# Linear cross-attention with residual, then a quantised SwiGLU feed-forward with residual

A Trainium2 kernel in raw Bass, and a series of changes to it. Each change is traced through the code, then its result is given.

The first phase runs sixteen batches through a software pipeline: `mixer` calls `mixer_turn` on each engine, and turn number `p * XS + k` works on several batches at different stages (layer statistics, exponentials, key-value product, residual, second normalisation, transpose). Beside it, the first gate and up weights are dequantised in four column slices into `wgu`. The transposed tokens are kept as a high part `xh` and a remainder `xl`, which `products` multiplies with split weights while later weight items are decoded two slots at a time. Scratch tensors `early1` and `early2` serve the first phase in space that `R1` and `R2` use for tokens and weights. Engines are ordered by counting semaphores, some of which VectorE credits at the start so that waits on items 0 and 1 are already met.

## The inputs

The reference program's inputs, by name, type and shape:

~~~text
x: float32 [16, 128, 1024]
ctx_4096: float32 [16, 128, 1024]
L0_ffn_gate_codes: int32 [2752, 1024]
L0_ffn_gate_scales: float32 [2752, 16]
L0_ffn_up_codes: int32 [2752, 1024]
L0_ffn_up_scales: float32 [2752, 16]
L0_ffn_down_codes: int32 [1024, 2752]
L0_ffn_down_scales: float32 [1024, 43]
~~~

## The kernel

This version passes the check below. Parts that the changes do not touch are left out, as marked.

~~~python
from contextlib import ExitStack
import concourse.bass as bass
from concourse import mybir
F32 = mybir.dt.float32
F32R = mybir.dt.float32r
I32 = mybir.dt.int32
BF16 = mybir.dt.bfloat16
ALU = mybir.AluOpType
ACT = mybir.ActivationFunctionType
AX = mybir.AxisListType
P = 128
HEADS = 8
BLOCK = 64
EPS = 1e-5
WIDE = 512
XS = 4
LR = 4
LINES = [(0.30380716919898987, 1.1266502141952515), (0.1301555633544922, 0.12570476531982422),
         (0.09966795146465302, 0.014562471769750118), (0.09105003625154495, 0.0),
         (0.08134990185499191, -0.0017696022987365723), (0.09180294722318649, -0.02929653413593769),
         (0.12190717458724976, -0.16882604360580444), (0.2770431637763977, -1.2163453102111816)]
CENTRE = 7.0
class Batch:
    def __init__(self, p, j):
        self.n = p * XS + j
        self.xslot, self.xround = j % XS, p + j // XS
        self.slot, self.round = j % 2, p * (XS // 2) + j // 2
class Steps:
    def __init__(self, sem):
        self.sem, self.base, self.local = sem, 0, 0
    def mark(self, ins):
        ins.then_inc(self.sem, 1)
        self.local += 1
        return self.base + self.local
    def enter(self, p, per, first=0):
        start = self.base + self.local - first * per
        self.base, self.local, self.start, self.per = p * per + start, 0, start, per
    def leave(self, end):
        assert self.local == self.per, (self.local, self.per)
        self.base, self.local = self.start + end * self.per, 0
def wait(eng, sem, value):
    if not (isinstance(value, int) and value <= 0):
        eng.wait_ge(sem, value)
def xattn_ffn(nc, x, ctx, gu_codes, gu_scales, d_codes, d_scales, out):
    B, C, N = x.shape
    T = B * C
    GU = gu_codes.shape[0]
    KT = d_codes.shape[0]
    HT = N // P
    TB = T // WIDE
    TT = T // P
    HALF = P // 2
    QT = WIDE // P
    FULL = KT - 1
    ITEM = HT * P
    assert C == P and ITEM == N and GU == 2 * FULL + 1 and N == 2 * WIDE and T == TB * WIDE
    assert QT == XS and B % XS == 0 and B >= 2 * XS and FULL % 2 == 1 and TB == 4
    NI = GU + KT
    x1_dram = nc.dram_tensor("x1_scratch", (B, P, N), F32).ap()
    wd_dram = nc.dram_tensor("wd_scratch", (KT, P, N), F32).ap()
    inter_dram = nc.dram_tensor("inter_scratch", (TT, P, KT, P), F32).ap()
    with ExitStack() as st:
        def sb(name, shape, dt):
            return st.enter_context(nc.sbuf_tensor(name, shape, dt))
        def sem(name):
            return st.enter_context(nc.semaphore(name))
        with nc.sbuf_tensor("early1", [P, 2 * HT * T], F32) as early1, nc.sbuf_tensor("early2", [P, 8 * ITEM], F32) as early2:
# ... lines 68 to 70 left out
        F = sb("F", [P, 15 * N], F32)
# ... lines 72 to 86 left out
        nmr = sb("nmr", [P, 1], F32)
        nmr2 = sb("nmr2", [P, 1], F32)
        nkmax = sb("nkmax", [P, 1], F32)
        ksum = sb("ksum", [P, 1], F32)
        rksum = [sb(f"rksum{s}", [P, 1], F32) for s in range(2)]
        rden = sb("rden", [P, HT * HEADS], F32)
        kvs = sb("kvs", [P, P], F32)
        banks = [st.enter_context(nc.psum_tensor(f"bank{i}", [P, 2, WIDE], F32)) for i in range(4)]
        xh, xl = [R1[:, :].rearrange("p (b q t n) -> p b q t n", b=TB, q=2, t=HT)[:, :, q] for q in range(2)]
        wgu = R2[:, :].rearrange("p (s q g n) -> p s q g n", s=2, q=2, g=2)
        def f(i, n=1):
            return F[:, i * N:(i + n) * N]
        codes = [f(0).bitcast(I32), f(1).bitcast(I32)]
        scales = [f(2), f(3)]
        code7 = [f(4).bitcast(BF16)[:, s * N:(s + 1) * N] for s in range(2)]
        lines = [f(5 + i) for i in range(LR)]
        low, high = f(9), f(10)
        w = [f(11), f(12)]
        silu = [F[:, 13 * N + s * WIDE:13 * N + (s + 1) * WIDE] for s in range(2)]
        inter = [F[:, 14 * N + s * WIDE:14 * N + (s + 1) * WIDE] for s in range(2)]
        xs, cs = [f(13), f(9), f(0), f(12)], [f(14), f(1)]
        x1 = [f(2), f(3)]
        expq = [f(4), f(11)]
        expk, expkT, ctxT, rdenw, x2 = f(5), f(6), f(7), f(8), f(10)
        pCtxT, pAttn, pX2T = [banks[i][:, :, :].rearrange("p a n -> p (a n)") for i in (0, 2, 3)]
        pRdenT, pExpkT = pAttn, pCtxT
        pDen = banks[1][:, 0, 0:HT * HEADS]
        pKV = banks[1][:, 1, 0:P]
        SLICES = B // XS
        SL = N // SLICES
        assert 4 * N <= 2 * HT * WIDE and 7 * 2 * SL + SL <= 4 * ITEM
        at0 = 3 * 2 * HT * WIDE
        fcodes = early1[:, at0:at0 + 2 * N].bitcast(I32).rearrange("p (i n) -> p i n", i=2)
        fscales = early1[:, at0 + 2 * N:at0 + 4 * N].rearrange("p (i n) -> p i n", i=2)
        small = [early2[:, 4 * ITEM + i * 2 * SL:4 * ITEM + (i + 1) * 2 * SL].rearrange("p (i n) -> p i n", i=2) for i in range(7)]
        flines, flow, fhigh, fw = small[0:LR], small[LR], small[LR + 1], small[LR + 2]
        fcode7 = early2[:, 4 * ITEM + 14 * SL:4 * ITEM + 15 * SL].bitcast(BF16).rearrange("p (i n) -> p i n", i=2)
        HW = KT * WIDE
        IT = KT * P
        wdh, wdl = [R1[:, 0:2 * HW].rearrange("p (k q n) -> p k q n", k=KT, q=2)[:, :, q] for q in range(2)]
        WB = 2 * HT * WIDE // (2 * WIDE)
        ih = [R2[:, 0:IT], R1[:, 2 * HW:2 * HW + IT]]
        il = [R1[:, 2 * HW + IT:2 * HW + 2 * IT], R1[:, 2 * HW + 2 * IT:2 * HW + 3 * IT]]
        FS = 15
        rest = [IT, IT + WIDE, 5 * ITEM, 5 * ITEM + WIDE, 7 * ITEM, 7 * ITEM + WIDE, 4 * ITEM]
        stage = [F[:, k * WIDE:(k + 1) * WIDE] for k in range(FS)] + \
# ... lines 133 to 139 left out
        GROUPS = [(0, 4), (4, 8), (8, 12), (12, FS), (FS, FS + 2), (FS + 2, FS + 4), (FS + 4, FS + 6), (FS + 6, KT)]
# ... lines 141 to 145 left out
        mv_ready, rstd_ready, nmr_ready = sem("mv_ready"), sem("rstd_ready"), sem("nmr_ready")
        mv2_ready, rstd2_ready, nmr2_ready = sem("mv2_ready"), sem("rstd2_ready"), sem("nmr2_ready")
        kmax_ready, expq_ready, expk_ready = sem("kmax_ready"), sem("expq_ready"), sem("expk_ready")
        ctx_turned, ctxT_ready = sem("ctx_turned"), sem("ctxT_ready")
        expk_turned, expkT_ready = sem("expk_turned"), sem("expkT_ready")
        den_done, rden_ready, rdenw_ready = sem("den_done"), sem("rden_ready"), sem("rdenw_ready")
        rksum_ready, rden_turned = sem("rksum_ready"), sem("rden_turned")
        kv_done, kvs_ready, softq_ready = sem("kv_done"), sem("kvs_ready"), sem("softq_ready")
        attn_done, x1_ready, x2_ready = sem("attn_done"), sem("x1_ready"), sem("x2_ready")
        x2_turned, xh_ready, xl_ready = sem("x2_turned"), sem("xh_ready"), sem("xl_ready")
        fcodes_in, fscales_in, fcode7_ready = sem("fcodes_in"), sem("fscales_in"), sem("fcode7_ready")
        fline_ready, fmerged, fsum_ready = sem("fline_ready"), sem("fmerged"), sem("fsum_ready")
        fw_ready, fwh_ready, fwl_ready = sem("fw_ready"), sem("fwh_ready"), sem("fwl_ready")
        codes_in = [sem(f"codes_in{s}") for s in range(2)]
        scales_in = [sem(f"scales_in{s}") for s in range(2)]
        code7_ready, line_ready, lines_merged = sem("code7_ready"), sem("line_ready"), sem("lines_merged")
        w_ready, wh_ready, wl_ready = sem("w_ready"), sem("wh_ready"), sem("wl_ready")
        wd_stored = [sem(f"wd_stored{s}") for s in range(2)]
        gate_done, up_done, silu_ready = sem("gate_done"), sem("up_done"), sem("silu_ready")
# ... lines 165 to 178 left out
        NCONST = 3
        LOOPS = B // XS - 1
        PAIRS = FULL // 2
        TILES = 2 * TT
        def batch(p, k, d):
            if isinstance(p, int) and not 0 <= p * XS + k - d < B:
                return None
            return Batch(p, k - d)
        def mixer(engine, turn, stages):
            for k in range(XS):
                turn(0, k)
            with engine.Fori(0, LOOPS) as p:
                for k in range(XS, 2 * XS):
                    turn(p, k)
            for k in range(XS, XS + stages - 1):
                turn(LOOPS, k)
        def tokens_of(v, b):
            cols = slice(b.xslot * P, (b.xslot + 1) * P)
            if isinstance(b.n, int):
                return v[:, b.xround, :, cols]
            return v[:, bass.ds(b.xround, 1), :, cols].rearrange("p o t n -> p (o t) n")
        def slice_at(p, k):
            g = p + k // XS
            return (None if isinstance(g, int) and g >= SLICES else g), k % XS
        def columns(v, g):
            return v[:, :, g * SL:(g + 1) * SL] if isinstance(g, int) else v[:, :, bass.ds(g * SL, SL)]
# ... lines 205 to 207 left out
            def load_codes(slot, src):
                sp.dma_start(codes[slot], src).then_inc(codes_in[slot], 16)
            def load_scales(slot, src):
                sp.dma_start(scales[slot], src.unsqueeze(1).to_broadcast([2, BLOCK, ITEM])).then_inc(scales_in[slot], 16)
            def at(a, i):
                return a[i] if isinstance(i, int) else a[bass.ds(i, 1)].rearrange("o p n -> (o p) n")
            def load_item(n, slot, cod, scl, i):
                wait(sp, code7_ready, n - 1)
                load_codes(slot, at(cod, i))
                wait(sp, w_ready, n - 1)
                load_scales(slot, at(scl, i))
            def load_x(b):
                sp.dma_start(xs[b.xslot], at(x, b.n)).then_inc(x_in[b.xslot], 16)
            def load_ctx(b):
                sp.dma_start(cs[b.slot], at(ctx, b.n)).then_inc(ctx_in[b.slot], 16)
            def mixer_turn(p, k):
                b, old = batch(p, k, 0), batch(p, k, XS)
                if old:
                    sp.wait_ge(x1_ready, old.n + 1)
                if b and batch(p, k, 2):
                    load_x(b)
                    sp.wait_ge(ctx_turned, b.n - 1)
                    sp.wait_ge(expk_ready, b.n - 1)
                    load_ctx(b)
                if old:
                    sp.dma_start(at(x1_dram, old.n), x1[old.slot]).then_inc(x1_free[old.slot], 16)
# ... lines 234 to 252 left out
            def store_block(c, tb, rows=None):
                s = tb % 2
                sp.wait_ge(blocks_done, c * TB + tb + 1 + TB)
                if rows is None:
                    dst = inter_dram[tb * QT:(tb + 1) * QT, :, bass.ds(c, 1), :].rearrange("q p o n -> p (q o) n")
                    sp.dma_start(dst, inter[s].rearrange("p (q n) -> p q n", q=QT)).then_inc(inter_stored[s], 16)
                    return
                for a in range(2):
                    dst = inter_dram[tb * QT:(tb + 1) * QT, a * HALF:(a + 1) * HALF, c, :].rearrange("q p n -> p q n")
                    sp.dma_start(dst, inter[s][0:HALF, :].rearrange("p (q n) -> p q n", q=QT)).then_inc(inter_stored[s], 16)
            def store_wd(c, par):
                sp.wait_ge(w_ready, c * 3 + 3)
                sp.dma_start(at(wd_dram, c), w[par]).then_inc(wd_stored[par], 16)
# ... lines 266 to 277 left out
            def load_stage(half, g):
                a, b = GROUPS[g]
                src = wd_dram[a:b, :, half * WIDE:(half + 1) * WIDE].rearrange("k p n -> p k n")
                if a < FS:
                    dst = F[:, a * WIDE:b * WIDE].rearrange("p (k n) -> p k n", n=WIDE)
                else:
                    r = rest[a - FS]
                    dst = R2[:, r:r + (b - a) * WIDE].bitcast(F32).rearrange("p (k n) -> p k n", n=WIDE)
                sp.dma_start(dst, src).then_inc(stage_in[g], 16)
            def load_tile(t, slot, half, cols=(0, KT)):
                g = t + half * TT
                wait(sp, il_ready, g - 1)
                a, b = cols
                dst = it[slot][:, a * P:b * P].rearrange("p (k n) -> p k n", n=P)
                src = inter_dram[t] if isinstance(t, int) else \
                    inter_dram[bass.ds(t, 1)].rearrange("o p k n -> (o p) k n")
                sp.dma_start(dst, src[:, a:b, :]).then_inc(inter_in[slot], 16)
# ... lines 295 to 330 left out
            def load_x1(t, slot, half):
                sp.dma_start(xo[slot], at(x1_dram, t)[:, half * WIDE:(half + 1) * WIDE]).then_inc(x1_in[slot], 16)
            def store_y(t, slot, half):
                sp.wait_ge(y_ready, t + half * TT + 1)
                sp.dma_start(at(out, t)[:, half * WIDE:(half + 1) * WIDE], yo[slot]).then_inc(y_stored[slot], 16)
            def tile_pair(q, half):
                for s in range(2):
                    t = q * 2 + s
                    load_tile(t, s, half)
                    store_y(t - 2, s, half)
                    load_x1(t, s, half)
# ... lines 342 to 358 left out
        def _(pool):
            own = Steps(pool_step)
            m = [own.mark(nc.gpsimd.memset(a, v)) for a, v in
                 ((ident[:, :], 0.0), (headmask[:, :], 1.0), (headsel[:, :], 1.0), (halfneg[:, :], -0.5), (one[:, :], 1.0), (eps[:, :], EPS))]
            pool.wait_ge(pool_step, m[-1])
            nc.gpsimd.affine_select(out=ident[:, :], in_=ident[:, :], compare_op=ALU.not_equal, fill=1.0, base=0,
                                    pattern=[[-1, P]], channel_multiplier=1).then_inc(consts_ready, 1)
            D = P // HEADS
            for a, cols in ((headmask[:, :].rearrange("p (h d) -> p h d", h=HEADS), D), (headsel[:, :].unsqueeze(2), 1)):
                k = own.mark(nc.gpsimd.affine_select(out=a, in_=a, compare_op=ALU.is_ge, fill=0.0, base=0,
                                                     pattern=[[-D, HEADS], [0, cols]], channel_multiplier=1))
                pool.wait_ge(pool_step, k)
                nc.gpsimd.affine_select(out=a, in_=a, compare_op=ALU.is_ge, fill=0.0, base=D - 1,
                                        pattern=[[D, HEADS], [0, cols]], channel_multiplier=-1).then_inc(consts_ready, 1)
            def inverse_root(mv_ready, n, dst, mid, src, mid_ready, ready):
                pool.wait_ge(mv_ready, n + 1)
                nc.gpsimd.tensor_tensor(mid, src, eps[:, :], ALU.add).then_inc(mid_ready, 1)
                pool.wait_ge(mid_ready, n + 1)
                nc.gpsimd.tensor_tensor(dst, mid, halfneg[:, :], ALU.pow).then_inc(ready, 1)
            def mixer_turn(p, k):
                a, b, c = batch(p, k, 0), batch(p, k, 3), batch(p, k, 1)
                g, j = slice_at(p, k)
                if a:
                    wait(pool, expq_ready, a.n)
                    inverse_root(mv_ready, a.n, rstd[:, :], veps[:, :], mv[:, 1:2], veps_ready, rstd_ready)
                if g is not None and j == XS - 1:
                    pool.wait_ge(fmerged, g * 6 + 6)
                    wait(pool, fwh_ready, g)
                    nc.gpsimd.tensor_tensor(fw, fhigh, flow, ALU.add).then_inc(fsum_ready, 1)
                if b:
                    wait(pool, x2_ready, b.n)
                    inverse_root(mv2_ready, b.n, rstd2[:, :], veps2[:, :], mv2[:, 1:2], veps2_ready, rstd2_ready)
                if g is not None and j == XS - 1:
                    pool.wait_ge(fscales_in, 32)
                    pool.wait_ge(fsum_ready, g + 1)
                    nc.gpsimd.tensor_tensor(fw, fw, columns(fscales, g), ALU.mult).then_inc(fw_ready, 1)
                if j == 0 and not (isinstance(p, int) and p * XS + k == 0):
                    h = p + k // XS - 1
                    pool.wait_ge(fwh_ready, h + 1)
                    nc.gpsimd.tensor_tensor(columns(wgu[:, 0, 1], h), fw, columns(wgu[:, 0, 0], h).bitcast(F32),
                                            ALU.subtract).then_inc(fwl_ready, 1)
                if c:
                    pool.wait_ge(rden_ready, c.n + 1)
                    wait(pool, rden_turned, c.n)
                    nc.gpsimd.tensor_tensor(rdenw.rearrange("p (t d) -> p t d", d=D),
                                            rden[:, :].unsqueeze(2).to_broadcast([P, HT * HEADS, D]),
                                            one[:, :].unsqueeze(2).to_broadcast([P, HT * HEADS, D]),
                                            ALU.mult).then_inc(rdenw_ready, 1)
            mixer(pool, mixer_turn, 4)
        def lines_of(act, n, s, middle=None):
            act.wait_ge(code7_ready, n + 1)
            for q in range(8):
                if q < LR:
                    wait(act, lines_merged, (n - 1) * 6 + [4, 4, 5, 6][q])
                else:
                    act.wait_ge(lines_merged, n * 6 + [1, 1, 2, 3][q - LR])
                slope, offset = LINES[q]
                nc.scalar.activation(lines[q % LR], code7[s], ACT.Copy, bias=offset, scale=slope).then_inc(line_ready, 1)
                if q == LR - 1 and middle:
                    middle()
        @block.scalar
        def _(act):
            def hi_of(n, s, c, g, par):
                act.wait_ge(w_ready, n + 1)
                wait(act, up_done, (c - 1) * TB)
                nc.scalar.activation(wgu[:, par, 0, g], w[s], ACT.Copy).then_inc(wh_ready, 1)
            def flines_of(g, qs):
                if 0 in qs:
                    act.wait_ge(fcodes_in, 16)
                    nc.scalar.activation(fcode7, columns(fcodes, g), ACT.Copy, bias=-CENTRE).then_inc(fcode7_ready, 1)
                act.wait_ge(fcode7_ready, g + 1)
                for q in qs:
                    wait(act, fmerged, (g - 1) * 6 + [4, 4, 5, 6][q] if q < LR else g * 6 + [1, 1, 2, 3][q - LR])
                    slope, offset = LINES[q]
                    nc.scalar.activation(flines[q % LR], fcode7, ACT.Copy, bias=offset, scale=slope).then_inc(fline_ready, 1)
            def mixer_turn(p, k):
                a, b, c = batch(p, k, 0), batch(p, k, 3), batch(p, k, 2)
                g, j = slice_at(p, k)
                if a:
                    act.wait_ge(nmr_ready, a.n + 1)
                    wait(act, attn_done, a.n - 1)
                    nc.scalar.activation(expq[a.slot], xs[a.xslot], ACT.Exp, bias=nmr[:, :], scale=rstd[:, :]).then_inc(expq_ready, 1)
                    act.wait_ge(kmax_ready, a.n + 1)
                    wait(act, expk_turned, a.n)
                    wait(act, rksum_ready, a.n)
                    nc.scalar.activation(expk, cs[a.slot], ACT.Exp, bias=nkmax[:, :], accum_out=ksum[:, :]).then_inc(expk_ready, 1)
                if g is not None and j == 0:
                    flines_of(g, range(LR))
                if g is not None and j == 1:
                    flines_of(g, range(LR, 8))
                if g is not None and j == XS - 1:
                    act.wait_ge(fw_ready, g + 1)
                    nc.scalar.activation(columns(wgu[:, 0, 0], g), fw, ACT.Copy).then_inc(fwh_ready, 1)
                if b:
                    act.wait_ge(x2_turned, b.n + 1)
                    nc.scalar.copy(tokens_of(xh, b), pX2T.rearrange("p (t n) -> p t n", t=HT)).then_inc(xh_ready, 1)
                if a:
                    act.wait_ge(ctx_turned, a.n + 1)
                    wait(act, kv_done, a.n)
                    nc.scalar.copy(ctxT, pCtxT).then_inc(ctxT_ready, 1)
                    act.wait_ge(expk_turned, a.n + 1)
                    nc.scalar.copy(expkT, pExpkT).then_inc(expkT_ready, 1)
                if c:
                    act.wait_ge(nmr2_ready, c.n + 1)
                    nc.scalar.activation(x2, x1[c.slot], ACT.Identity, bias=nmr2[:, :], scale=rstd2[:, :]).then_inc(x2_ready, 1)
            mixer(act, mixer_turn, 2)
            def silu_of(c, tb):
                act.wait_ge(gate_done, c * TB + tb + 1)
                act.wait_ge(blocks_done, c * TB + tb - 1 + TB)
                nc.scalar.activation(silu[tb % 2], banks[tb][:, 0, :], ACT.Silu).then_inc(silu_ready, 1)
            def chunk_pair(p, first=0):
                for j in range(2):
                    c = p * 2 + j
                    n = p * 6 + 2 + 3 * j
                    if j >= first:
                        lines_of(act, n, j)
                    silu_of(c, 0)
                    lines_of(act, n + 1, 1 - j)
                    silu_of(c, 1)
                    lines_of(act, n + 2, j, lambda: hi_of(n + 1, 1 - j, c + 1, 0, 1 - j))
                    hi_of(n + 2, j, c + 1, 1, 1 - j)
                    silu_of(c, 2)
                    silu_of(c, 3)
            def last_turns():
                mixer_turn(LOOPS, XS + 1)
                mixer_turn(LOOPS, XS + 2)
            act.wait_ge(kv_done, B)
            act.wait_ge(rden_turned, B)
            lines_of(act, 2, 0, last_turns)
            chunk_pair(0, 1)
            with act.Fori(1, PAIRS) as p:
                chunk_pair(p)
            c = FULL - 1
            lines_of(act, NI - 3, 0)
            silu_of(c, 0)
            lines_of(act, NI - 2, 1)
            hi_of(NI - 2, 1, FULL, 0, 1)
            silu_of(c, 1)
            lines_of(act, NI - 1, 0)
            silu_of(c, 2)
            silu_of(c, 3)
            def last_block(tb):
                s = tb % 2
                act.wait_ge(gate_done, FULL * TB + tb + 1)
                act.wait_ge(blocks_done, FULL * TB + tb - 1 + TB)
                nc.scalar.activation(silu[s][0:HALF, :], banks[tb][0:HALF, 0, :], ACT.Silu).then_inc(silu_ready, 1)
                act.wait_ge(inter_stored[s], 16 * (2 * FULL + 2 * (tb // 2)))
                nc.scalar.copy(inter[s][0:HALF, :], banks[tb][HALF:P, 0, :]).then_inc(up_copied, 1)
            def split_weights(half, a=0, b=KT):
                for k in range(a, b):
                    for g, (start, _) in enumerate(GROUPS):
                        if start == k:
                            act.wait_ge(stage_in[g], 16 * (half + 1))
                    if half:
                        act.wait_ge(down_step, KT * (TT - 1) + k + 1)
                    nc.scalar.copy(wdh[:, k, :], stage[k]).then_inc(wdh_ready, 1)
            def split_tile(g, slot, uses):
                act.wait_ge(inter_in[slot], uses)
                wait(act, down_step, (g - 1) * KT)
                nc.scalar.copy(ih[slot], it[slot]).then_inc(ih_ready, 1)
            last_block(0)
            split_weights(0, 0, WB // 2)
# ... lines 521 to 544 left out
        def _(dve):
            own = Steps(dve_step)
            def after(token):
                dve.wait_ge(dve_step, token)
# ... lines 549 to 552 left out
            def centre(s, uses):
                dve.wait_ge(codes_in[s], uses)
                nc.vector.tensor_scalar(code7[s], codes[s], CENTRE, None, ALU.subtract).then_inc(code7_ready, 1)
            def merge(n, s, uses, middle=None, w_free=None):
                at = lambda q: lines[q % LR]
                vt = nc.vector
                dve.wait_ge(line_ready, n * 8 + 2)
                vt.scalar_tensor_tensor(low, at(0), 0.0, at(1), ALU.min, ALU.min).then_inc(lines_merged, 1)
                for q in (2, 3):
                    dve.wait_ge(line_ready, n * 8 + q + 1)
                    dve.wait_ge(lines_merged, n * 6 + q - 1)
                    vt.tensor_tensor(low, low, at(q), ALU.min).then_inc(lines_merged, 1)
                if middle:
                    middle()
                dve.wait_ge(line_ready, n * 8 + 6)
                vt.tensor_tensor(high, at(4), at(5), ALU.max).then_inc(lines_merged, 1)
                for q in (6, 7):
                    dve.wait_ge(line_ready, n * 8 + q + 1)
                    dve.wait_ge(lines_merged, n * 6 + q - 2)
                    vt.tensor_tensor(high, high, at(q), ALU.max).then_inc(lines_merged, 1)
                if w_free:
                    dve.wait_ge(*w_free)
                dve.wait_ge(lines_merged, n * 6 + 6)
                after(own.mark(vt.scalar_tensor_tensor(w[s], high, 0.0, low, ALU.max, ALU.add)))
                dve.wait_ge(scales_in[s], uses)
                vt.tensor_tensor(w[s], w[s], scales[s], ALU.mult).then_inc(w_ready, 1)
            def lo_of(m, s, g, par):
                dve.wait_ge(wh_ready, m + 1)
                nc.vector.tensor_tensor(wgu[:, par, 1, g], w[s], wgu[:, par, 0, g].bitcast(F32), ALU.subtract).then_inc(wl_ready, 1)
            for i, (count, n) in enumerate(((code7_ready, 2), (line_ready, 16), (lines_merged, 12), (w_ready, 2), (wh_ready, 2),
                                            (wl_ready, 2), (codes_in[0], 16), (codes_in[1], 16), (scales_in[0], 16), (scales_in[1], 16))):
                nc.vector.memset(credit[:, TB + 2 + i:TB + 3 + i], 0.0).then_inc(count, n)
            def stats(src, bn_, mv_, ready):
                for i in range(2):
                    nc.vector.bn_stats(bn_[:, i, :], src[:, i * WIDE:(i + 1) * WIDE])
                dve.drain()
                nc.vector.bn_aggr(mv_[:, :], bn_[:, :, :].rearrange("p a n -> p (a n)")).then_inc(ready, 1)
            def fmerge(g, j, i):
                if g is None or j not in (1, 2):
                    return
                dst, op = (flow, ALU.min) if j == 1 else (fhigh, ALU.max)
                dve.wait_ge(fline_ready, g * 8 + (j - 1) * LR + i + 2)
                if i == 0:
                    wait(dve, fsum_ready, g)
                    m = nc.vector.scalar_tensor_tensor(dst, flines[0], 0.0, flines[1], op, op)
                else:
                    dve.wait_ge(fmerged, g * 6 + (j - 1) * 3 + i)
                    m = nc.vector.tensor_tensor(dst, dst, flines[i + 1], op)
                m.then_inc(fmerged, 1)
            def mixer_turn(p, k):
                a, b, c, d, e = [batch(p, k, i) for i in range(5)]
                g, j = slice_at(p, k)
                if a:
                    dve.wait_ge(x_in[a.xslot], (a.xround + 1) * 16)
                    stats(xs[a.xslot], bn, mv, mv_ready)
                if d:
                    dve.wait_ge(attn_done, d.n + 1)
                    dve.wait_ge(x1_free[d.slot], (d.round + 1) * 16)
                    nc.vector.tensor_tensor(x1[d.slot], xs[d.xslot], pAttn, ALU.add).then_inc(x1_ready, 1)
                    dve.wait_ge(x1_ready, d.n + 1)
                    stats(x1[d.slot], bn2, mv2, mv2_ready)
                if a:
                    dve.wait_ge(rstd_ready, a.n + 1)
                    nc.vector.scalar_tensor_tensor(nmr[:, :], mv[:, 0:1], -1.0, rstd[:, :], ALU.mult, ALU.mult).then_inc(nmr_ready, 1)
                if c:
                    dve.wait_ge(kv_done, c.n + 1)
                    dve.wait_ge(rksum_ready, c.n + 1)
                    nc.vector.scalar_tensor_tensor(kvs[:, :], pKV, rksum[c.slot][:, :], headmask[:, :], ALU.mult, ALU.mult).then_inc(kvs_ready, 1)
                if b:
                    dve.wait_ge(expk_ready, b.n + 1)
                    nc.vector.reciprocal(rksum[b.slot][:, :], ksum[:, :]).then_inc(rksum_ready, 1)
                if c:
                    dve.wait_ge(rden_turned, c.n + 1)
                    nc.vector.tensor_tensor(expq[c.slot], expq[c.slot], pRdenT, ALU.mult).then_inc(softq_ready, 1)
                fmerge(g, j, 0)
                if a:
                    dve.wait_ge(ctx_in[a.slot], (a.round + 1) * 16)
                    nc.vector.tensor_reduce(nkmax[:, :], cs[a.slot], AX.X, ALU.max, negate=True).then_inc(kmax_ready, 1)
                if d:
                    dve.wait_ge(rstd2_ready, d.n + 1)
                    nc.vector.scalar_tensor_tensor(nmr2[:, :], mv2[:, 0:1], -1.0, rstd2[:, :], ALU.mult, ALU.mult).then_inc(nmr2_ready, 1)
                fmerge(g, j, 1)
                if e:
                    dve.wait_ge(xh_ready, e.n + 1)
                    h, l = (tokens_of(v, e) for v in (xh, xl))
                    nc.vector.tensor_tensor(l, pX2T.rearrange("p (t n) -> p t n", t=HT), h.bitcast(F32), ALU.subtract).then_inc(xl_ready, 1)
                if b:
                    dve.wait_ge(den_done, b.n + 1)
                    nc.vector.reciprocal(rden[:, :], pDen).then_inc(rden_ready, 1)
                fmerge(g, j, 2)
            dve.wait_ge(consts_ready, NCONST)
            mixer(dve, mixer_turn, 3)
            def block_out(c, tb):
                dve.wait_ge(silu_ready, c * TB + tb + 1)
                dve.wait_ge(up_done, c * TB + tb + 1)
                wait(dve, inter_stored[tb % 2], c * 32 + 16 * (tb // 2))
                nc.vector.tensor_tensor(inter[tb % 2], silu[tb % 2], banks[tb][:, 1, :], ALU.mult).then_inc(blocks_done, 1)
            centre(0, 32)
            mixer_turn(LOOPS, XS + 2)
            def chunk_pair(p):
                for j in range(2):
                    c = p * 2 + j
                    n = p * 6 + 2 + 3 * j
                    def uses(i):
                        return p * 48 + 16 * ((2 + 3 * j + i) // 2 + 1)
                    def after_low():
                        if isinstance(n, int) and n == 2:
                            mixer_turn(LOOPS, XS + 3)
                        centre(1 - j, uses(1))
                    def after_low_3():
                        dve.wait_ge(w_ready, n + 2)
                        lo_of(c * 2 + 2, 1 - j, 0, 1 - j)
                        centre(1 - j, uses(3))
                    merge(n, j, uses(0), after_low)
                    block_out(c, 0)
                    merge(n + 1, 1 - j, uses(1), lambda: centre(j, uses(2)))
                    block_out(c, 1)
                    merge(n + 2, j, uses(2), after_low_3, (wd_stored[j], p * 16 + 16))
                    dve.wait_ge(w_ready, n + 3)
                    lo_of(c * 2 + 3, j, 1, 1 - j)
                    block_out(c, 2)
                    block_out(c, 3)
            chunk_pair(0)
            with dve.Fori(1, PAIRS) as p:
                own.enter(p, 6, first=1)
                chunk_pair(p)
            own.leave(PAIRS)
            c = FULL - 1
            def loads(n):
                return 16 * (n // 2 + 1)
            merge(NI - 3, 0, loads(NI - 3), lambda: centre(1, loads(NI - 2)))
            block_out(c, 0)
            merge(NI - 2, 1, loads(NI - 2), lambda: centre(0, loads(NI - 1)))
            dve.wait_ge(w_ready, NI - 1)
            lo_of(2 * FULL, 1, 0, 1)
            block_out(c, 1)
            merge(NI - 1, 0, loads(NI - 1), None, (wd_stored[0], 16 * (FULL // 2 + 1)))
            block_out(c, 2)
            block_out(c, 3)
            def last_block(tb):
                s = tb % 2
                dve.wait_ge(silu_ready, FULL * TB + tb + 1)
                dve.wait_ge(up_copied, tb + 1)
                nc.vector.tensor_tensor(inter[s][0:HALF, :], inter[s][0:HALF, :], silu[s][0:HALF, :], ALU.mult).then_inc(blocks_done, 1)
            def split_weights(half, a=0, b=KT):
                for k in range(a, b):
                    dve.wait_ge(wdh_ready, half * KT + k + 1)
                    nc.vector.tensor_tensor(wdl[:, k, :], stage[k], wdh[:, k, :].bitcast(F32), ALU.subtract).then_inc(wdl_ready, 1)
            def lo_of_tile(slot, a=0, b=FULL):
                cols = slice(a * P, b * P)
                return nc.vector.tensor_tensor(il[slot][:, cols], it[slot][:, cols], ih[slot].bitcast(F32)[:, cols], ALU.subtract)
            def lo_last(slot):
                h = ih[slot].bitcast(F32)
                nc.vector.tensor_tensor(ih[slot][HALF:P, FULL * P:], it[slot][HALF:P, FULL * P:], h[HALF:P, FULL * P:],
                                        ALU.subtract).then_inc(il_ready, 1)
            def split_tile(g, slot):
                dve.wait_ge(ih_ready, g + 1)
                lo_of_tile(slot)
                lo_last(slot)
            def tile_out(g, slot, uses):
                dve.wait_ge(down_step, (g + 1) * KT)
                dve.wait_ge(x1_in[slot], uses)
                wait(dve, y_stored[slot], uses - 16)
                nc.vector.tensor_tensor(yo[slot], xo[slot], banks[slot][:, 0, :], ALU.add).then_inc(y_ready, 1)
            for tb, (a, b) in enumerate(((0, WB // 2), (WB // 2, WB + WB // 2), (0, 0), (WB + WB // 2, FS))):
                last_block(tb)
# ... lines 719 to 747 left out
        def _(pe):
            def turn_tiles(dst, src):
                for t in range(HT):
                    i = pe.transpose(dst[:, t * P:(t + 1) * P], src[:, t * P:(t + 1) * P], ident[:, :])
                return i
            def mixer_turn(p, k):
                a, b, c = [batch(p, k, i) for i in range(3)]
                if a:
                    pe.wait_ge(ctx_in[a.slot], (a.round + 1) * 16)
                    wait(pe, expkT_ready, a.n)
                    turn_tiles(pCtxT, cs[a.slot]).then_inc(ctx_turned, 1)
                if b:
                    pe.wait_ge(rdenw_ready, b.n + 1)
                    wait(pe, x1_ready, b.n)
                    turn_tiles(pRdenT, rdenw).then_inc(rden_turned, 1)
                if a:
                    pe.wait_ge(expq_ready, a.n + 1)
                    wait(pe, rden_ready, a.n)
                    for t in range(HT):
                        i = pe.matmul(pDen[:, t * HEADS:(t + 1) * HEADS], expq[a.slot][:, t * P:(t + 1) * P], headsel[:, :],
                                      start=True, stop=True)
                    i.then_inc(den_done, 1)
                    pe.wait_ge(expk_ready, a.n + 1)
                    pe.wait_ge(ctxT_ready, a.n + 1)
                    turn_tiles(pExpkT, expk).then_inc(expk_turned, 1)
                if b:
                    pe.wait_ge(kvs_ready, b.n + 1)
                    pe.wait_ge(softq_ready, b.n + 1)
                    for h in range(2):
                        i = pe.matmul(pAttn[:, h * WIDE:(h + 1) * WIDE], kvs[:, :], expq[b.slot][:, h * WIDE:(h + 1) * WIDE],
                                      start=True, stop=True)
                    i.then_inc(attn_done, 1)
                if a:
                    pe.wait_ge(expkT_ready, a.n + 1)
                    wait(pe, kvs_ready, a.n)
                    for t in range(HT):
                        i = pe.matmul(pKV, expkT[:, t * P:(t + 1) * P], ctxT[:, t * P:(t + 1) * P],
                                      start=(t == 0), stop=(t == HT - 1))
                    i.then_inc(kv_done, 1)
                if c:
                    pe.wait_ge(x2_ready, c.n + 1)
                    wait(pe, xl_ready, c.n)
                    turn_tiles(pX2T, x2).then_inc(x2_turned, 1)
            pe.wait_ge(consts_ready, NCONST)
            mixer(pe, mixer_turn, 2)
            def products(dst, par, g, tb):
                for t in range(HT):
                    hi, lo = (wgu[:, par, q, g, t * P:(t + 1) * P] for q in range(2))
                    pe.matmul(dst, hi, xh[:, tb, t, :], start=(t == 0), stop=False)
                    pe.matmul(dst, hi, xl[:, tb, t, :], start=False, stop=False)
                    i = pe.matmul(dst, lo, xh[:, tb, t, :], start=False, stop=(t == HT - 1))
                return i
            def gate(c, par, tb):
                pe.wait_ge(blocks_done, c * TB + tb + 1)
                if tb == 0:
                    pe.wait_ge(wl_ready, c * 2 + 1)
                products(banks[tb][:, 0, :], par, 0, tb).then_inc(gate_done, 1)
            def up(c, par, tb):
                if tb == 0:
                    pe.wait_ge(wl_ready, c * 2 + 2)
                products(banks[tb][:, 1, :], par, 1, tb).then_inc(up_done, 1)
            def chunk(c, par, first=0):
                for tb in range(first, TB):
                    gate(c, par, tb)
                    up(c, par, tb)
            pe.wait_ge(xl_ready, QT)
            pe.wait_ge(expkT_ready, B)
            pe.wait_ge(fwl_ready, SLICES)
            gate(0, 0, 0)
            mixer_turn(LOOPS, XS + 1)
            up(0, 0, 0)
            pe.wait_ge(rden_ready, B)
            pe.wait_ge(kvs_ready, B)
            pe.wait_ge(x1_ready, B)
            pe.wait_ge(xl_ready, B)
            chunk(0, 0, 1)
            with pe.Fori(0, PAIRS) as p:
                for j in range(2):
                    chunk(p * 2 + (1 + j), 1 - j)
            for tb in range(TB):
                pe.wait_ge(blocks_done, FULL * TB + tb + 1)
                pe.wait_ge(wl_ready, GU)
                products(banks[tb][:, 0, :], 1, 0, tb).then_inc(gate_done, 1)
            def tile(g, slot, half, first=False, k0=0):
                pe.wait_ge(il_ready, g + 1)
                wait(pe, y_ready, g - 1)
                dst = banks[slot][:, 0, :]
                for k in range(k0, KT):
# ... lines 836 to 846 left out
            def first_part(t):
                dst, h, l = banks[t][:, 0, :], ih[t], il[t]
                pe.wait_ge(blocks_done, FULL * TB + TB + t + 1)
                pe.wait_ge(ih_first, t + 1)
                for k in range(FS):
# ... lines 852 to 870 left out
def kernel(x, ctx_4096, L0_ffn_gate_codes, L0_ffn_gate_scales, L0_ffn_up_codes, L0_ffn_up_scales,
# ... lines 872 to 876 left out
    I, H = L0_ffn_gate_codes.shape
    full, half = I // P, I % P
    def turned(codes, scales, a, b):
        c = np.asarray(codes)[a:b].T.reshape(H // P, P, b - a).transpose(1, 0, 2)
        s = np.asarray(scales)[a:b].T.reshape(H // P, 2, b - a).transpose(1, 0, 2)
        return c, s
# ... lines 883 to 899 left out
    for name, a in arrays.items():
        ins[f"in_{name}"] = np.ascontiguousarray(a)
        args.append(nc.dram_tensor(f"in_{name}", a.shape, mybir.dt.from_np(a.dtype), kind="ExternalInput").ap())
    out = nc.dram_tensor("out_y", x.shape, F32, kind="ExternalOutput").ap()
# ... lines 904 to 907 left out
~~~

## The check

Each version is built for the chip and then run in the instruction-level simulator with its race detector on. The run must end, and the outputs must be finite and agree with the reference within bounds. A version can fail by a data race (a PSUM bank conflict among them), a semaphore race, a deadlock, NaN or inf, wrong values, a read of memory that it has not written, or a refusal by the build. The simulator fills memory that was never written with NaN and refuses most reads of bytes that still belong to an earlier tile.

## Change 1, to the kernel above

~~~diff
--- before.py
+++ after.py
@@ -114,13 +114,16 @@
         pKV = banks[1][:, 1, 0:P]
         SLICES = B // XS
         SL = N // SLICES
-        assert 4 * N <= 2 * HT * WIDE and 7 * 2 * SL + SL <= 4 * ITEM
-        at0 = 3 * 2 * HT * WIDE
+        at0, at1 = 3 * 2 * HT * WIDE, 4 * ITEM
+        assert 4 * N + 13 * SL <= 2 * HT * WIDE and 2 * SL + N <= 4 * ITEM
         fcodes = early1[:, at0:at0 + 2 * N].bitcast(I32).rearrange("p (i n) -> p i n", i=2)
         fscales = early1[:, at0 + 2 * N:at0 + 4 * N].rearrange("p (i n) -> p i n", i=2)
-        small = [early2[:, 4 * ITEM + i * 2 * SL:4 * ITEM + (i + 1) * 2 * SL].rearrange("p (i n) -> p i n", i=2) for i in range(7)]
-        flines, flow, fhigh, fw = small[0:LR], small[LR], small[LR + 1], small[LR + 2]
-        fcode7 = early2[:, 4 * ITEM + 14 * SL:4 * ITEM + 15 * SL].bitcast(BF16).rearrange("p (i n) -> p i n", i=2)
+        small = [early1[:, at0 + 4 * N + i * 2 * SL:at0 + 4 * N + (i + 1) * 2 * SL].rearrange("p (i n) -> p i n", i=2)
+                 for i in range(LR + 2)]
+        flines, flow, fhigh = small[0:LR], small[LR], small[LR + 1]
+        fcode7 = early1[:, at0 + 4 * N + 12 * SL:at0 + 4 * N + 13 * SL].bitcast(BF16).rearrange("p (i n) -> p i n", i=2)
+        fw = early2[:, at1:at1 + 2 * SL].rearrange("p (i n) -> p i n", i=2)
+        xf = early2[:, at1 + 2 * SL:at1 + 2 * SL + N].rearrange("p (t n) -> p t n", t=HT)
         HW = KT * WIDE
         IT = KT * P
         wdh, wdl = [R1[:, 0:2 * HW].rearrange("p (k q n) -> p k q n", k=KT, q=2)[:, :, q] for q in range(2)]
~~~

The change moves `flines`, `flow`, `fhigh` and `fcode7` into the last block of `early1`, moves `fw` within `early2`, and defines an unused `xf`. Two things are to be checked: whether writes to `xh` and `xl` in that block follow the last reads of the moved buffers, and whether `hi_of` writes `wgu[:, 1, 0, 0]` only after Pool's last read of `fw`.

A block is `2 * HT * WIDE` = 8192 words, so block 3 starts at 24576, with `xh` up to 28671 and `xl` from 28672. The moved buffers take 13 * 256 words from 28672, under `xl` of batches 12 to 15. VectorE's last merge waits for `fline_ready` 32, after ScalarE's last read of `fcode7`, and itself reads `flines` last. Pool's add waits for `fmerged` 24 and reads `fhigh` and `flow` last. It raises `fsum_ready` to 4, the multiply then raises `fw_ready` to 4, and ScalarE waits for that at turn 15 before copying batch 12 into `xh`. That copy makes `xh_ready` 13, which VectorE needs before its first `xl` write there. All reads come first.

`fw` is now words 4096 to 4607 of `early2`, the start of `wgu[:, 1, 0, 0]`. The first write there is `hi_of` for item 3 in `chunk_pair(0, 1)`, after `silu_of(0, 0)` waits for `gate_done` 1. PE issues that gate after `pe.wait_ge(fwl_ready, SLICES)`, whose fourth increment is Pool's last read of `fw`. The order holds, and `xf` names no instruction.

Verdict: it passes the check.

Result: the version passed the check.

## Change 2, to the kernel above

This one passes the check and is taken as given; a later change starts from it.

~~~diff
--- before.py
+++ after.py
@@ -404,7 +404,7 @@
                                             rden[:, :].unsqueeze(2).to_broadcast([P, HT * HEADS, D]),
                                             one[:, :].unsqueeze(2).to_broadcast([P, HT * HEADS, D]),
                                             ALU.mult).then_inc(rdenw_ready, 1)
-            mixer(pool, mixer_turn, 4)
+            mixer(pool, mixer_turn, 5)
         def lines_of(act, n, s, middle=None):
             act.wait_ge(code7_ready, n + 1)
             for q in range(8):
~~~

## Change 3, on top of change 2

~~~diff
--- before.py
+++ after.py
@@ -93,6 +93,8 @@
         kvs = sb("kvs", [P, P], F32)
         banks = [st.enter_context(nc.psum_tensor(f"bank{i}", [P, 2, WIDE], F32)) for i in range(4)]
         xh, xl = [R1[:, :].rearrange("p (b q t n) -> p b q t n", b=TB, q=2, t=HT)[:, :, q] for q in range(2)]
+        early_tokens = early1[:, :].rearrange("p (b q t n) -> p b q t n", b=TB, q=2, t=HT)
+        mh, mf = early_tokens[:, :, 0], early_tokens[:, :, 1]
         wgu = R2[:, :].rearrange("p (s q g n) -> p s q g n", s=2, q=2, g=2)
         def f(i, n=1):
             return F[:, i * N:(i + n) * N]
@@ -152,7 +154,7 @@
         rksum_ready, rden_turned = sem("rksum_ready"), sem("rden_turned")
         kv_done, kvs_ready, softq_ready = sem("kv_done"), sem("kvs_ready"), sem("softq_ready")
         attn_done, x1_ready, x2_ready = sem("attn_done"), sem("x1_ready"), sem("x2_ready")
-        x2_turned, xh_ready, xl_ready = sem("x2_turned"), sem("xh_ready"), sem("xl_ready")
+        x2_turned, xf_ready, xl_ready = sem("x2_turned"), sem("xf_ready"), sem("xl_ready")
         fcodes_in, fscales_in, fcode7_ready = sem("fcodes_in"), sem("fscales_in"), sem("fcode7_ready")
         fline_ready, fmerged, fsum_ready = sem("fline_ready"), sem("fmerged"), sem("fsum_ready")
         fw_ready, fwh_ready, fwl_ready = sem("fw_ready"), sem("fwh_ready"), sem("fwl_ready")
@@ -376,7 +378,7 @@
                 pool.wait_ge(mid_ready, n + 1)
                 nc.gpsimd.tensor_tensor(dst, mid, halfneg[:, :], ALU.pow).then_inc(ready, 1)
             def mixer_turn(p, k):
-                a, b, c = batch(p, k, 0), batch(p, k, 3), batch(p, k, 1)
+                a, b, c, e = [batch(p, k, d) for d in (0, 3, 1, 4)]
                 g, j = slice_at(p, k)
                 if a:
                     wait(pool, expq_ready, a.n)
@@ -385,18 +387,21 @@
                     pool.wait_ge(fmerged, g * 6 + 6)
                     wait(pool, fwh_ready, g)
                     nc.gpsimd.tensor_tensor(fw, fhigh, flow, ALU.add).then_inc(fsum_ready, 1)
-                if b:
-                    wait(pool, x2_ready, b.n)
-                    inverse_root(mv2_ready, b.n, rstd2[:, :], veps2[:, :], mv2[:, 1:2], veps2_ready, rstd2_ready)
-                if g is not None and j == XS - 1:
                     pool.wait_ge(fscales_in, 32)
                     pool.wait_ge(fsum_ready, g + 1)
                     nc.gpsimd.tensor_tensor(fw, fw, columns(fscales, g), ALU.mult).then_inc(fw_ready, 1)
-                if j == 0 and not (isinstance(p, int) and p * XS + k == 0):
+                if j == 0 and not (isinstance(p, int) and p * XS + k in (0, B + XS)):
                     h = p + k // XS - 1
                     pool.wait_ge(fwh_ready, h + 1)
                     nc.gpsimd.tensor_tensor(columns(wgu[:, 0, 1], h), fw, columns(wgu[:, 0, 0], h).bitcast(F32),
                                             ALU.subtract).then_inc(fwl_ready, 1)
+                if b:
+                    wait(pool, x2_ready, b.n)
+                    inverse_root(mv2_ready, b.n, rstd2[:, :], veps2[:, :], mv2[:, 1:2], veps2_ready, rstd2_ready)
+                if e:
+                    pool.wait_ge(xf_ready, e.n + 1)
+                    nc.gpsimd.tensor_tensor(tokens_of(mf, e).bitcast(F32R), tokens_of(mf, e), tokens_of(mh, e),
+                                            ALU.subtract).then_inc(xl_ready, 1)
                 if c:
                     pool.wait_ge(rden_ready, c.n + 1)
                     wait(pool, rden_turned, c.n)
@@ -451,7 +456,9 @@
                     nc.scalar.activation(columns(wgu[:, 0, 0], g), fw, ACT.Copy).then_inc(fwh_ready, 1)
                 if b:
                     act.wait_ge(x2_turned, b.n + 1)
-                    nc.scalar.copy(tokens_of(xh, b), pX2T.rearrange("p (t n) -> p t n", t=HT)).then_inc(xh_ready, 1)
+                    turned = pX2T.rearrange("p (t n) -> p t n", t=HT)
+                    nc.scalar.copy(tokens_of(mh, b).bitcast(F32R), turned)
+                    nc.scalar.copy(tokens_of(mf, b), turned).then_inc(xf_ready, 1)
                 if a:
                     act.wait_ge(ctx_turned, a.n + 1)
                     wait(act, kv_done, a.n)
@@ -600,7 +607,7 @@
                     m = nc.vector.tensor_tensor(dst, dst, flines[i + 1], op)
                 m.then_inc(fmerged, 1)
             def mixer_turn(p, k):
-                a, b, c, d, e = [batch(p, k, i) for i in range(5)]
+                a, b, c, d = [batch(p, k, i) for i in range(4)]
                 g, j = slice_at(p, k)
                 if a:
                     dve.wait_ge(x_in[a.xslot], (a.xround + 1) * 16)
@@ -632,10 +639,6 @@
                     dve.wait_ge(rstd2_ready, d.n + 1)
                     nc.vector.scalar_tensor_tensor(nmr2[:, :], mv2[:, 0:1], -1.0, rstd2[:, :], ALU.mult, ALU.mult).then_inc(nmr2_ready, 1)
                 fmerge(g, j, 1)
-                if e:
-                    dve.wait_ge(xh_ready, e.n + 1)
-                    h, l = (tokens_of(v, e) for v in (xh, xl))
-                    nc.vector.tensor_tensor(l, pX2T.rearrange("p (t n) -> p t n", t=HT), h.bitcast(F32), ALU.subtract).then_inc(xl_ready, 1)
                 if b:
                     dve.wait_ge(den_done, b.n + 1)
                     nc.vector.reciprocal(rden[:, :], pDen).then_inc(rden_ready, 1)
@@ -657,7 +660,7 @@
                         return p * 48 + 16 * ((2 + 3 * j + i) // 2 + 1)
                     def after_low():
                         if isinstance(n, int) and n == 2:
-                            mixer_turn(LOOPS, XS + 3)
+                            dve.wait_ge(x2_turned, B)
                         centre(1 - j, uses(1))
                     def after_low_3():
                         dve.wait_ge(w_ready, n + 2)
@@ -786,7 +789,7 @@
                     i.then_inc(kv_done, 1)
                 if c:
                     pe.wait_ge(x2_ready, c.n + 1)
-                    wait(pe, xl_ready, c.n)
+                    wait(pe, xf_ready, c.n)
                     turn_tiles(pX2T, x2).then_inc(x2_turned, 1)
             pe.wait_ge(consts_ready, NCONST)
             mixer(pe, mixer_turn, 2)
@@ -819,6 +822,7 @@
             pe.wait_ge(rden_ready, B)
             pe.wait_ge(kvs_ready, B)
             pe.wait_ge(x1_ready, B)
+            pe.wait_ge(xf_ready, B)
             pe.wait_ge(xl_ready, B)
             chunk(0, 0, 1)
             with pe.Fori(0, PAIRS) as p:
~~~

ScalarE now copies `pX2T` into `mh` and `mf`, views of `early1`, and Pool, in VectorE's place, subtracts in place in `mf`. Two things are to be checked: whether `products` may read through `xh` and `xl` in `R1` the bytes written through `early1`, and whether the `xf_ready` and `x2_turned` waits keep `pX2T` and `x2` until their last reads.

`mh` and `mf` split `early1` with the same rearrangement that `xh` and `xl` apply to `R1`. ScalarE's copies now go through `mh` and `mf`, and Pool's result goes back into `mf`; the diff takes out the writes through `xh` and `xl`. `early1`'s `with` block closes before `F` is made, and `R1` is a different tensor over those bytes. `gate(0, 0, 0)` starts once `xl_ready` is 4, `expkT_ready` 16 and `fwl_ready` 4. Its first matmul in `products` reads `xh[:, tb, t, :]` with `tb` and `t` 0: tokens of batches 0 to 3, through `R1`, where the bytes still belong to `early1`. The check refuses that read. The intended words are at those addresses; what is broken is the check's rule on bytes that still belong to an earlier tile.

`xf_ready` sits on the second copy of `pX2T`; the Trainium skill's "PSUM" page calls ScalarE's queue strict FIFO, so PE's `wait(pe, xf_ready, c.n)` covers both copies. ScalarE waits for `x2_turned` before rewriting `x2`, and VectorE for 16 before writing `high`. This place holds; the version stops at the gate's read.

Verdict: it reads memory that it has not written, or goes out of bounds.

Result: the version read memory that it had not written, or went out of bounds.

~~~text
RuntimeError: Attempt to read data for sbuf tensor R1 (id: 8) accessed memory that's potentially conflicting with
  - early1 (line 67, 
~~~

## Change 4, on top of change 1

~~~diff
--- before.py
+++ after.py
@@ -155,7 +155,7 @@
         rksum_ready, rden_turned = sem("rksum_ready"), sem("rden_turned")
         kv_done, kvs_ready, softq_ready = sem("kv_done"), sem("kvs_ready"), sem("softq_ready")
         attn_done, x1_ready, x2_ready = sem("attn_done"), sem("x1_ready"), sem("x2_ready")
-        x2_turned, xh_ready, xl_ready = sem("x2_turned"), sem("xh_ready"), sem("xl_ready")
+        x2_turned, xf_ready, xl_ready = sem("x2_turned"), sem("xf_ready"), sem("xl_ready")
         fcodes_in, fscales_in, fcode7_ready = sem("fcodes_in"), sem("fscales_in"), sem("fcode7_ready")
         fline_ready, fmerged, fsum_ready = sem("fline_ready"), sem("fmerged"), sem("fsum_ready")
         fw_ready, fwh_ready, fwl_ready = sem("fw_ready"), sem("fwh_ready"), sem("fwl_ready")
@@ -379,7 +379,7 @@
                 pool.wait_ge(mid_ready, n + 1)
                 nc.gpsimd.tensor_tensor(dst, mid, halfneg[:, :], ALU.pow).then_inc(ready, 1)
             def mixer_turn(p, k):
-                a, b, c = batch(p, k, 0), batch(p, k, 3), batch(p, k, 1)
+                a, b, c, e = [batch(p, k, d) for d in (0, 3, 1, 4)]
                 g, j = slice_at(p, k)
                 if a:
                     wait(pool, expq_ready, a.n)
@@ -388,18 +388,21 @@
                     pool.wait_ge(fmerged, g * 6 + 6)
                     wait(pool, fwh_ready, g)
                     nc.gpsimd.tensor_tensor(fw, fhigh, flow, ALU.add).then_inc(fsum_ready, 1)
-                if b:
-                    wait(pool, x2_ready, b.n)
-                    inverse_root(mv2_ready, b.n, rstd2[:, :], veps2[:, :], mv2[:, 1:2], veps2_ready, rstd2_ready)
-                if g is not None and j == XS - 1:
                     pool.wait_ge(fscales_in, 32)
                     pool.wait_ge(fsum_ready, g + 1)
                     nc.gpsimd.tensor_tensor(fw, fw, columns(fscales, g), ALU.mult).then_inc(fw_ready, 1)
-                if j == 0 and not (isinstance(p, int) and p * XS + k == 0):
+                if j == 0 and not (isinstance(p, int) and p * XS + k in (0, B + XS)):
                     h = p + k // XS - 1
                     pool.wait_ge(fwh_ready, h + 1)
                     nc.gpsimd.tensor_tensor(columns(wgu[:, 0, 1], h), fw, columns(wgu[:, 0, 0], h).bitcast(F32),
                                             ALU.subtract).then_inc(fwl_ready, 1)
+                if b:
+                    wait(pool, x2_ready, b.n)
+                    inverse_root(mv2_ready, b.n, rstd2[:, :], veps2[:, :], mv2[:, 1:2], veps2_ready, rstd2_ready)
+                if e:
+                    pool.wait_ge(xf_ready, e.n + 1)
+                    nc.gpsimd.tensor_tensor(tokens_of(xl, e), xf, tokens_of(xh, e).bitcast(F32),
+                                            ALU.subtract).then_inc(xl_ready, 1)
                 if c:
                     pool.wait_ge(rden_ready, c.n + 1)
                     wait(pool, rden_turned, c.n)
@@ -407,7 +410,7 @@
                                             rden[:, :].unsqueeze(2).to_broadcast([P, HT * HEADS, D]),
                                             one[:, :].unsqueeze(2).to_broadcast([P, HT * HEADS, D]),
                                             ALU.mult).then_inc(rdenw_ready, 1)
-            mixer(pool, mixer_turn, 4)
+            mixer(pool, mixer_turn, 5)
         def lines_of(act, n, s, middle=None):
             act.wait_ge(code7_ready, n + 1)
             for q in range(8):
@@ -454,7 +457,10 @@
                     nc.scalar.activation(columns(wgu[:, 0, 0], g), fw, ACT.Copy).then_inc(fwh_ready, 1)
                 if b:
                     act.wait_ge(x2_turned, b.n + 1)
-                    nc.scalar.copy(tokens_of(xh, b), pX2T.rearrange("p (t n) -> p t n", t=HT)).then_inc(xh_ready, 1)
+                    turned = pX2T.rearrange("p (t n) -> p t n", t=HT)
+                    nc.scalar.copy(tokens_of(xh, b), turned)
+                    wait(act, xl_ready, b.n)
+                    nc.scalar.copy(xf, turned).then_inc(xf_ready, 1)
                 if a:
                     act.wait_ge(ctx_turned, a.n + 1)
                     wait(act, kv_done, a.n)
@@ -488,6 +494,7 @@
             act.wait_ge(kv_done, B)
             act.wait_ge(rden_turned, B)
             lines_of(act, 2, 0, last_turns)
+            act.wait_ge(xl_ready, B)
             chunk_pair(0, 1)
             with act.Fori(1, PAIRS) as p:
                 chunk_pair(p)
@@ -635,10 +642,6 @@
                     dve.wait_ge(rstd2_ready, d.n + 1)
                     nc.vector.scalar_tensor_tensor(nmr2[:, :], mv2[:, 0:1], -1.0, rstd2[:, :], ALU.mult, ALU.mult).then_inc(nmr2_ready, 1)
                 fmerge(g, j, 1)
-                if e:
-                    dve.wait_ge(xh_ready, e.n + 1)
-                    h, l = (tokens_of(v, e) for v in (xh, xl))
-                    nc.vector.tensor_tensor(l, pX2T.rearrange("p (t n) -> p t n", t=HT), h.bitcast(F32), ALU.subtract).then_inc(xl_ready, 1)
                 if b:
                     dve.wait_ge(den_done, b.n + 1)
                     nc.vector.reciprocal(rden[:, :], pDen).then_inc(rden_ready, 1)
@@ -660,7 +663,7 @@
                         return p * 48 + 16 * ((2 + 3 * j + i) // 2 + 1)
                     def after_low():
                         if isinstance(n, int) and n == 2:
-                            mixer_turn(LOOPS, XS + 3)
+                            dve.wait_ge(x2_turned, B)
                         centre(1 - j, uses(1))
                     def after_low_3():
                         dve.wait_ge(w_ready, n + 2)
@@ -789,7 +792,7 @@
                     i.then_inc(kv_done, 1)
                 if c:
                     pe.wait_ge(x2_ready, c.n + 1)
-                    wait(pe, xl_ready, c.n)
+                    wait(pe, xf_ready, c.n)
                     turn_tiles(pX2T, x2).then_inc(x2_turned, 1)
             pe.wait_ge(consts_ready, NCONST)
             mixer(pe, mixer_turn, 2)
@@ -822,6 +825,7 @@
             pe.wait_ge(rden_ready, B)
             pe.wait_ge(kvs_ready, B)
             pe.wait_ge(x1_ready, B)
+            pe.wait_ge(xf_ready, B)
             pe.wait_ge(xl_ready, B)
             chunk(0, 0, 1)
             with pe.Fori(0, PAIRS) as p:
~~~

ScalarE now copies `pX2T` into `xh` and the single buffer `xf`, and Pool, in VectorE's place, subtracts to make `xl`. Two things are to be checked: whether ScalarE's `xl_ready` waits protect `xf` from the next copy and from `hi_of` without a cycle with Pool's `xf_ready` wait, and whether Pool's `xl` writes follow the last reads of `flines`, `flow`, `fhigh` and `fcode7`.

At turn i (`p * XS + k`) ScalarE copies batch i-3 and Pool subtracts batch i-4. At turn 7 ScalarE, holding batch 4, waits for `xl_ready` 4 before rewriting `xf`. Pool gives that at turn 7 from batch 3, needing `xf_ready` 4, which ScalarE raised at turn 6. Pool's earlier waits there on ScalarE, `expq_ready` 7, `fwh_ready` 1 and `x2_ready` 4, come from its turns 6, 3 and 5, and those on VectorE, `mv_ready` 8, `fmerged` 12 and `mv2_ready` 5, need nothing later than ScalarE's turn 5, so no cycle closes. `xh` is copied before `xf` on a queue that the Trainium skill's "PSUM" page calls strict FIFO, so `xf_ready` covers both copies, for Pool and for PE's next write of `pX2T`. VectorE waits for `x2_turned` 16 before it writes `high`, which shares `f(10)` with `x2`.

`last_turns` raises `xf_ready` to 16, and Pool's turn 19 raises `xl_ready` to 16. ScalarE waits for that before `chunk_pair(0, 1)`, whose `hi_of` calls overwrite `xf` under `wgu[:, 1, 0]`.

The moved buffers lie under `xl` of batches 12 to 15, written by Pool at turns 16 to 19. At turn 15 Pool waits for `fmerged` 24: VectorE's last merge has read `flines`, after `fline_ready` 32 covered the last read of `fcode7`. Pool's own add, the last read of `fhigh` and `flow`, raises `fsum_ready` to 4, which Pool awaits before its multiply. Every `xl` write there follows.

Verdict: it passes the check.

Result: the version passed the check.

## Change 5, on top of change 4

~~~diff
--- before.py
+++ after.py
@@ -610,7 +610,7 @@
                     m = nc.vector.tensor_tensor(dst, dst, flines[i + 1], op)
                 m.then_inc(fmerged, 1)
             def mixer_turn(p, k):
-                a, b, c, d, e = [batch(p, k, i) for i in range(5)]
+                a, b, c, d = [batch(p, k, i) for i in range(4)]
                 g, j = slice_at(p, k)
                 if a:
                     dve.wait_ge(x_in[a.xslot], (a.xround + 1) * 16)
@@ -663,7 +663,7 @@
                         return p * 48 + 16 * ((2 + 3 * j + i) // 2 + 1)
                     def after_low():
                         if isinstance(n, int) and n == 2:
-                            dve.wait_ge(x2_turned, B)
+                            mixer_turn(LOOPS, XS + 3)
                         centre(1 - j, uses(1))
                     def after_low_3():
                         dve.wait_ge(w_ready, n + 2)
@@ -792,7 +792,7 @@
                     i.then_inc(kv_done, 1)
                 if c:
                     pe.wait_ge(x2_ready, c.n + 1)
-                    wait(pe, xf_ready, c.n)
+                    wait(pe, xl_ready, c.n)
                     turn_tiles(pX2T, x2).then_inc(x2_turned, 1)
             pe.wait_ge(consts_ready, NCONST)
             mixer(pe, mixer_turn, 2)
@@ -825,7 +825,6 @@
             pe.wait_ge(rden_ready, B)
             pe.wait_ge(kvs_ready, B)
             pe.wait_ge(x1_ready, B)
-            pe.wait_ge(xf_ready, B)
             pe.wait_ge(xl_ready, B)
             chunk(0, 0, 1)
             with pe.Fori(0, PAIRS) as p:
~~~

PE's turn waits on `xl_ready` in place of `xf_ready`, PE's later `xf_ready` wait goes, and VectorE calls `mixer_turn(LOOPS, XS + 3)` in place of waiting on `x2_turned`. Two things are to be checked: whether VectorE's first write of `high` still follows PE's last read of `x2`, and whether Pool can raise `xl_ready` to `c.n` without needing PE's waiting turn.

`high` and `x2` are both `f(10)`. PE last reads `x2` at turn 17 (`p * XS + k`), making `x2_turned` 16. VectorE's added call is turn 19: its batches 16 to 19 are out of range and its slice is 4, so it emits nothing. The first write of `high`, for item 2, waits for `line_ready` 22. The credit is 16, and four lines make 20; then `last_turns` runs, and its turn 18 waits for `x2_turned` 16 before ScalarE can issue the lines that make 22. The write follows PE's read.

PE's turn 17 waits for `xl_ready` 15, given by Pool's turn 18 from batch 14. That needs `xf_ready` 15 from ScalarE's turn 17, which needs `x2_turned` 15 from PE's turn 16. Pool's turn 18 also needs `mv2_ready` 16, from `attn_done` 16, again PE's turn 16.

In general, PE's turn i needs Pool's turn i+1, whose `mv_ready`, `mv2_ready` and `xf_ready` rest on `den_done`, `attn_done` and `x2_turned` from PE's turn i-1. No circle forms. Each subtraction waits for `xf_ready` `e.n + 1`, so `xl_ready` 16 covers the wait that was dropped.

Verdict: it passes the check.

Result: the version passed the check.
